# Moving the store and reload of normalised rows from ScalarE to GpSimd in the first phase, with GpSimd's group loop unrolled

A Trainium2 kernel in raw Bass, reviewed for correctness before it was run.

## The reference

~~~python
import numpy as np
import jax
import jax.numpy as jnp
def _softmax(x, axis=-1):
    return jax.nn.softmax(x, axis=axis)
def _gelu(x):
    return jax.nn.gelu(x, approximate=True)
def _silu(x):
    return jax.nn.silu(x)
def _sigmoid(x):
    return jax.nn.sigmoid(x)
def _layernorm(x, axis=-1, eps=1e-05):
    m = jnp.mean(x, axis=axis, keepdims=True)
    v = jnp.var(x, axis=axis, keepdims=True)
    return (x - m) / jnp.sqrt(v + eps)
def _scatter_add(tgt, idx, src, axis=0):
    return tgt.at[idx].add(src)
def _segment_sum(src, seg, n):
    return jax.ops.segment_sum(src, seg, n)
kernel_name = 'mk_adj_resnorm_d2_adj_r2_09e47f'
def setup_inputs(seed: int=0):
    np.random.seed(seed)
    _w = jnp.asarray
    def _rec_inputs():
        import jax
        import jax.numpy as jnp
        _gk = jax.random.key(seed)
        x = 0.5001 + 0.2887 * jax.random.normal(jax.random.fold_in(_gk, 1), (8192, 64), jnp.float32)
        _a = jax.random.bernoulli(jax.random.fold_in(_gk, 2), 0.000488281, (8192, 8192))
        _a = jnp.logical_or(_a, jnp.swapaxes(_a, -1, -2))
        _a = jnp.logical_or(_a, jnp.eye(8192, dtype=bool))
        _af = _a.astype(jnp.float32)
        _af = _af * jax.random.uniform(jax.random.fold_in(_gk, 3), (8192, 8192), jnp.float32, 0.05, 1)
        adj = _af
        return (x, adj)
    x, adj = _rec_inputs()
    def _L0_gnn_setup():
        import jax, jax.numpy as jnp
        import numpy as np
        N = 5000
        DIM = 64
        F_CONST = 1.0
        B_CONST = 0.1
        R_CONST = 0.01
        key = jax.random.key(seed)
        k1, k2 = jax.random.split(key)
        t = jnp.zeros((1,), dtype=jnp.float32)
        x = jax.random.uniform(k1, (N, DIM), dtype=jnp.float32)
        A = jax.random.uniform(k2, (N, N), dtype=jnp.float32)
        return {'t': t, 'x': x, 'A': A}
    _L0_gnn_all = _L0_gnn_setup()
    _L0_gnn_in = {k: v for k, v in _L0_gnn_all.items() if k in ('t',)}
    del _L0_gnn_all
    def _L1_gnn_setup():
        import jax, jax.numpy as jnp
        import numpy as np
        N = 4096
        H = 64
        ALPHA = 0.2
        NEG_INF = -9000000000000000.0
        def gru_cell(x, h, w_ih, w_hh, b_ih, b_hh):
            gi = x @ w_ih.T + b_ih
            gh = h @ w_hh.T + b_hh
            ir, iz, inn = jnp.split(gi, 3, axis=1)
            hr, hz, hn = jnp.split(gh, 3, axis=1)
            r = jax.nn.sigmoid(ir + hr)
            z = jax.nn.sigmoid(iz + hz)
            n = jnp.tanh(inn + r * hn)
            return (1.0 - z) * n + z * h
        def gat(h, node_adj, edge_adj, W, a):
            hw = h @ W
            h_plus = (node_adj > 0).astype(hw.dtype) @ hw
            h_minus = (node_adj < 0).astype(hw.dtype) @ hw
            e_plus = jax.nn.leaky_relu(jnp.concatenate([h_plus, h_minus], axis=1) @ a, ALPHA)
            e_minus = jax.nn.leaky_relu(jnp.concatenate([h_minus, h_plus], axis=1) @ a, ALPHA)
            att = jnp.where(edge_adj > 0, e_plus, NEG_INF)
            att = jnp.where(edge_adj < 0, e_minus, att)
            att = jax.nn.softmax(att, axis=1)
            return att * edge_adj @ hw
        key = jax.random.key(seed)
        ks = jax.random.split(key, 12)
        f32 = jnp.float32
        inp = {'h': jax.random.normal(ks[0], (N, H), f32), 'node_adj': jax.random.normal(ks[1], (N, N), f32), 'edge_adj': jax.random.normal(ks[2], (N, N), f32), 'W_gat': jax.random.normal(ks[3], (H, H), f32) * (1.414 * np.sqrt(6.0 / (2 * H))), 'a_gat': jax.random.normal(ks[4], (2 * H, 1), f32) * (1.414 * np.sqrt(6.0 / (2 * H + 1))), 'w_ih_e': jax.random.normal(ks[5], (3 * H, 2 * H), f32) * 0.01, 'w_hh_e': jax.random.normal(ks[6], (3 * H, H), f32) * 0.01, 'b_ih_e': jnp.zeros((3 * H,), f32), 'b_hh_e': jnp.zeros((3 * H,), f32), 'w_ih_n': jax.random.normal(ks[7], (3 * H, H), f32) * 0.01, 'w_hh_n': jax.random.normal(ks[8], (3 * H, H), f32) * 0.01, 'b_ih_n': jnp.zeros((3 * H,), f32), 'b_hh_n': jnp.zeros((3 * H,), f32)}
        return inp
    _L1_gnn_all = _L1_gnn_setup()
    _L1_gnn_in = {k: v for k, v in _L1_gnn_all.items() if k in ('W_gat', 'a_gat', 'w_ih_e', 'w_hh_e', 'b_ih_e', 'b_hh_e', 'w_ih_n', 'w_hh_n', 'b_ih_n', 'b_hh_n')}
    del _L1_gnn_all
    return {'x': x, 'adj': adj, 'L0_gnn_t': _L0_gnn_in['t'], 'L1_gnn_W_gat': _L1_gnn_in['W_gat'], 'L1_gnn_a_gat': _L1_gnn_in['a_gat'], 'L1_gnn_w_ih_e': _L1_gnn_in['w_ih_e'], 'L1_gnn_w_hh_e': _L1_gnn_in['w_hh_e'], 'L1_gnn_b_ih_e': _L1_gnn_in['b_ih_e'], 'L1_gnn_b_hh_e': _L1_gnn_in['b_hh_e'], 'L1_gnn_w_ih_n': _L1_gnn_in['w_ih_n'], 'L1_gnn_w_hh_n': _L1_gnn_in['w_hh_n'], 'L1_gnn_b_ih_n': _L1_gnn_in['b_ih_n'], 'L1_gnn_b_hh_n': _L1_gnn_in['b_hh_n']}
def reference(x, adj, L0_gnn_t, L1_gnn_W_gat, L1_gnn_a_gat, L1_gnn_w_ih_e, L1_gnn_w_hh_e, L1_gnn_b_ih_e, L1_gnn_b_hh_e, L1_gnn_w_ih_n, L1_gnn_w_hh_n, L1_gnn_b_ih_n, L1_gnn_b_hh_n):
    import jax
    import jax.numpy as jnp
    def _L0_gnn_ref(t, x, A):
        import jax, jax.numpy as jnp
        import numpy as np
        N = 5000
        DIM = 64
        F_CONST = 1.0
        B_CONST = 0.1
        R_CONST = 0.01
        Ax = A @ x
        outer = R_CONST * jnp.sum(x * Ax, axis=1, keepdims=True)
        return F_CONST - B_CONST * x - outer
    def _L1_gnn_ref(h, node_adj, edge_adj, W_gat, a_gat, w_ih_e, w_hh_e, b_ih_e, b_hh_e, w_ih_n, w_hh_n, b_ih_n, b_hh_n):
        import jax, jax.numpy as jnp
        import numpy as np
        N = 4096
        H = 64
        ALPHA = 0.2
        NEG_INF = -9000000000000000.0
        def gru_cell(x, h, w_ih, w_hh, b_ih, b_hh):
            gi = x @ w_ih.T + b_ih
            gh = h @ w_hh.T + b_hh
            ir, iz, inn = jnp.split(gi, 3, axis=1)
            hr, hz, hn = jnp.split(gh, 3, axis=1)
            r = jax.nn.sigmoid(ir + hr)
            z = jax.nn.sigmoid(iz + hz)
            n = jnp.tanh(inn + r * hn)
            return (1.0 - z) * n + z * h
        def gat(h, node_adj, edge_adj, W, a):
            hw = h @ W
            h_plus = (node_adj > 0).astype(hw.dtype) @ hw
            h_minus = (node_adj < 0).astype(hw.dtype) @ hw
            e_plus = jax.nn.leaky_relu(jnp.concatenate([h_plus, h_minus], axis=1) @ a, ALPHA)
            e_minus = jax.nn.leaky_relu(jnp.concatenate([h_minus, h_plus], axis=1) @ a, ALPHA)
            att = jnp.where(edge_adj > 0, e_plus, NEG_INF)
            att = jnp.where(edge_adj < 0, e_minus, att)
            att = jax.nn.softmax(att, axis=1)
            return att * edge_adj @ hw
        d_node = jnp.diag(node_adj)
        d_edge = jnp.diag(edge_adj)
        A_node = node_adj - jnp.diag(d_node)
        A_edge = edge_adj - jnp.diag(d_edge)
        node_support = jnp.concatenate([(A_node > 0).astype(h.dtype) @ h, (A_node < 0).astype(h.dtype) @ h], axis=1)
        edge_output = gru_cell(node_support, h, w_ih_e, w_hh_e, b_ih_e, b_hh_e)
        edge_support = gat(h, A_node, A_edge, W_gat, a_gat)
        node_output = gru_cell(edge_support, h, w_ih_n, w_hh_n, b_ih_n, b_hh_n)
        return d_edge[:, None] * edge_output + d_node[:, None] * node_output
    x = _layernorm(x + _L0_gnn_ref(L0_gnn_t, x, adj), axis=-1)
    x = _layernorm(x + _L1_gnn_ref(x, adj, adj, L1_gnn_W_gat, L1_gnn_a_gat, L1_gnn_w_ih_e, L1_gnn_w_hh_e, L1_gnn_b_ih_e, L1_gnn_b_hh_e, L1_gnn_w_ih_n, L1_gnn_w_hh_n, L1_gnn_b_ih_n, L1_gnn_b_hh_n), axis=-1)
    return x
_drawn_inputs = setup_inputs
def setup_inputs(seed=0):
    import zlib
    import numpy as np
    out = dict(_drawn_inputs(seed))
    spreads = {'L1_gnn_b_ih_e': (0.0, 0.36),
     'L1_gnn_b_hh_e': (0.0, 0.701),
     'L1_gnn_b_ih_n': (0.0, 0.4),
     'L1_gnn_b_hh_n': (0.0, 0.697)}
    factors = {'L1_gnn_W_gat': 6.741,
     'L1_gnn_w_hh_e': 6.071,
     'L1_gnn_w_ih_n': 6.818,
     'L1_gnn_w_hh_n': 6.075}
    for name, (base, spread) in spreads.items():
        noise = np.random.default_rng([zlib.crc32(name.encode()), seed]).standard_normal(out[name].shape)
        drawn = base * np.exp(spread * noise) if base else spread * noise
        out[name] = jnp.asarray(drawn.astype(out[name].dtype))
    for name, factor in factors.items():
        out[name] = (out[name] * factor).astype(out[name].dtype)
    return out
~~~

## The kernel before

This version passed the check below.

Parts that the change does not touch are left out, as marked.

~~~python
from contextlib import ExitStack
import concourse.bass as bass
from concourse import mybir
P = 128
Q = 32
G = P // Q
BANK = 512
D = 64
EPS = 1e-5
ALPHA = 0.2
NEG_INF = -9000000000000000.0
F_CONST, B_CONST, R_CONST = 1.0, 0.1, 0.01
ALU = mybir.AluOpType
ACT = mybir.ActivationFunctionType
F32 = mybir.dt.float32
BF16 = mybir.dt.bfloat16
F32R = mybir.dt.float32r
U32 = mybir.dt.uint32
I32 = mybir.dt.int32
AX = mybir.AxisListType.X
def carry(eng, s_carry):
    eng.sem_inc(s_carry, 1)
# ... lines 23 to 29 left out
def build_gnn(nc, x, adj, w_gat, a_gat, w_ih_e, w_hh_e, b_ih_e, b_hh_e, w_ih_n, w_hh_n, b_ih_n, b_hh_n, out):
    N = adj.shape[0]
    GQ = N // G
    C = GQ // Q
    NB = N // P
    assert N % 8192 == 0 and x.shape[1] == D
    STRIP = 4 * BANK
    SPT = N // STRIP
    RING = 8
    TPB = RING // SPT
    LNG = 8
    GROUPS = C // LNG
    GC = C // 2
    XG = C // 4
    K = N // BANK
    UC = 16
    SLOTS = 4
    HC = 4
    RH = BANK // Q // 2
    U = 2 * (C // UC)
    MS = 4
    H = 2 * U
    RB = BANK // Q
    scratch = nc.dram_tensor("h_rows", (N, D), F32, kind="Internal").ap()
    stack = ExitStack()
    def sem(name):
        return stack.enter_context(nc.semaphore(name))
    def keep(name, shape, dt):
        return stack.enter_context(nc.sbuf_tensor(name, shape, dt))
    with stack:
# ... lines 60 to 65 left out
        ps = stack.enter_context(nc.psum_tensor("ps", [P, 8, BANK], F32))
# ... lines 67 to 83 left out
        not_diag = keep("not_diag", [P, K + U // 2 - 1, Q], F32)
        power = keep("power", [P, LNG], F32)
        keep_x = keep("keep_x", [P, 1], F32)
        lsum = keep("lsum", [P, 4, LNG], F32)
        count = keep("count", [P, C], F32)
        some = keep("some", [P, C], F32)
# ... lines 90 to 101 left out
        ls = keep("ls", [P, 4, 4], F32)
        xn = final[:, :, :].rearrange("p a m -> p (a m)").rearrange("p (c d) -> p c d", d=D)
        x2 = mask[:, :, :, :].rearrange("p s c i -> p (s c i)")
        slot_view = [at[:, i, :, :].rearrange("p c i -> p (c i)") for i in range(4)]
# ... lines 106 to 109 left out
        wihn = slot_view[2][0:D, 2 * D:5 * D].rearrange("p (t d) -> p t d", d=D)
        sq = slot_view[3][:, 0:LNG * D].rearrange("p (c d) -> p c d", d=D)
        outer = slot_view[3][:, 512:512 + C * SPT].rearrange("p (c s) -> p c s", s=SPT)
        rowsign = slot_view[3][:, 1024:1024 + C * SPT].rearrange("p (c s) -> p c s", s=SPT)
# ... lines 114 to 123 left out
        s_nd = sem("not_diag_made")
        s_scr, s_scr_last = sem("h_stored"), sem("h_last_stored")
        s_hk, s_hk_last = [sem("h_back_even"), sem("h_back_odd")], sem("h_last_back")
        s_hi = [sem("high_first_half"), sem("high_second_half")]
        s_lo = [sem("low_first_half"), sem("low_second_half")]
# ... lines 129 to 134 left out
def one_pass(nc, b):
# ... lines 136 to 138 left out
    full = Full(nc, b)
    with nc.Block() as block:
        @block.sync
        def _(sp):
# ... lines 143 to 160 left out
        def _(dve):
            first.vector(dve)
            fast.vector(dve)
            compare(nc, dve, b, fast)
    with nc.Block() as block:
        @block.sync
        def _(sp):
            with sp.If(sp.value_load(flag[0:1, 0:1], min_val=0, max_val=1) > 0):
                full.sync(sp)
        @block.gpsimd
        def _(pool):
            with pool.If(pool.value_load(flag[0:1, 0:1], min_val=0, max_val=1) > 0):
                full.gpsimd(pool)
        @block.scalar
        def _(act):
            with act.If(act.value_load(flag[0:1, 0:1], min_val=0, max_val=1) > 0):
                full.scalar(act)
        @block.tensor
        def _(pe):
            with pe.If(pe.value_load(flag[0:1, 0:1], min_val=0, max_val=1) > 0):
                full.tensor(pe)
        @block.vector
        def _(dve):
            with dve.If(dve.value_load(flag[0:1, 0:1], min_val=0, max_val=1) > 0):
                full.vector(dve)
def load_unit(eng, b, prefix, k, v, groups=(0, 1, 2, 3)):
# ... lines 187 to 189 left out
    for g in groups:
        eng.dma_start(
            raw[Q * g:Q * g + Q, :, :],
            b["adj"][bass.ds(k * BANK + rows * (RH * Q), RH * Q),
                     GQ * g + UC * Q * wide:GQ * g + UC * Q * (wide + 1)].rearrange(
                "(f ii) m -> ii f m", ii=Q)).then_inc(b["s_raw"][prefix][slot], 16)
# ... lines 196 to 202 left out
def h_rows(b, grp):
    return b["scratch"][P * b["LNG"] * grp:P * b["LNG"] * (grp + 1), :]
def wait_half_back(eng, b, half):
    eng.wait_ge(b["s_hk"][half], 16 * (G - half))
    if half == 1:
        eng.wait_ge(b["s_hk_last"], 16)
def store_rows(eng, b, s_ln, grp, stored):
    LNG = b["LNG"]
    eng.wait_ge(s_ln, grp + 1)
    eng.dma_start(h_rows(b, grp).rearrange("(c p) d -> p c d", p=P),
                  b["xn"][:, LNG * grp:LNG * (grp + 1), :]).then_inc(stored, 16)
def rows_back(eng, b, grp, back):
    g, half, GC = grp // 2, grp % 2, b["GC"]
    eng.dma_start(b["hk"][Q * g:Q * g + Q, GC * half:GC * (half + 1), :],
# ... lines 217 to 236 left out
class First:
    SEMS = (
        "constants_made ident_made two_made weights_loaded diagonal_loaded biases_made weights_transposed "
        "weights_kept weight_products xt_transposed high_ready low_ready pair_ready gram_ready gram_free "
        "signs_summed vector_chain pool_chain row_shift_ready rows_shifted row_mean_ready squares_ready "
        "variance_ready rstd_ready signs_counted ln_done")
    def __init__(self, nc, b):
        self.nc, self.b = nc, b
        self.s = {n: b["sem"](n) for n in self.SEMS.split()}
        self.s_x = [b["sem"](f"x_loaded{i}") for i in range(4)]
        self.s_strip = [b["sem"](f"strip_loaded{i}") for i in range(b["RING"])]
        self.UNITS = b["LNG"] * b["SPT"]
    def load_x(self, eng, part):
        b = self.b
        cs = slice(part * b["C"] // 4, (part + 1) * b["C"] // 4)
        eng.dma_start(b["xn"][:, cs, :], b["x"].rearrange("(c p) d -> p c d", p=P)[:, cs, :]).then_inc(self.s_x[part], 16)
    def sync(self, sp):
        nc, b, s = self.nc, self.b, self.s
# ... lines 255 to 257 left out
        def load(tile, strip, slot):
            sp.dma_start(b["ring"][:, slot, :], adj[bass.ds(P * tile, P), STRIP * strip:STRIP * (strip + 1)]
                         ).then_inc(self.s_strip[slot], 16)
        for part in range(4):
            sp.wait_ge(self.s_x[part], 16)
        for slot in range(RING):
            load(slot // SPT, slot % SPT, slot)
        with nc.allow_non_contiguous_dma(reason="the diagonal, once"):
            sp.dma_start(b["dnat"][:, :], adj.rearrange("i j -> (i j)")[0:N * N:N + 1].rearrange(
                "(b p) -> p b", p=P)).then_inc(s["diagonal_loaded"], 16)
        with sp.Fori(1, C // TPB) as body:
            for slot in range(RING):
                sp.wait_ge(s["gram_free"], 2 + (body - 1) * RING + slot + 1)
# ... lines 271 to 278 left out
    def load_weights(self, pool):
        nc, b, s_w, wstage = self.nc, self.b, self.s["weights_loaded"], self.b["wstage"]
        gate_view = "(t n) k -> n t k"
        pool.dma_start(wstage[0:D, 0, :], b["w_gat"]).then_inc(s_w, 16)
        for dup in range(2):
            for m in range(2):
                pool.dma_start(wstage[0:D, 2 + 6 * m + dup:2 + 6 * m + 6:2, :],
                               b["w_ih_e"].rearrange(gate_view, t=3)[:, :, D * m:D * m + D]).then_inc(s_w, 16)
        pool.dma_start(wstage[0:D, 14:20:2, :], b["w_hh_e"].rearrange(gate_view, t=3)).then_inc(s_w, 16)
        pool.dma_start(wstage[0:D, 15:20:2, :], b["w_hh_n"].rearrange(gate_view, t=3)).then_inc(s_w, 16)
        pool.dma_start(wstage[0:D, 20:23, :], b["w_ih_n"].rearrange(gate_view, t=3)).then_inc(s_w, 16)
        with nc.allow_non_contiguous_dma(reason="a few hundred floats, once"):
            pool.dma_start(b["a12"][:, :], b["a_gat"].rearrange("(m d) o -> d (m o)", m=2)).then_inc(s_w, 16)
            for half, (ih, hh) in enumerate(((b["b_ih_e"], b["b_hh_e"]), (b["b_ih_n"], b["b_hh_n"]))):
                for which, vec in enumerate((ih, hh)):
                    pool.dma_start(b["bias"][D * half:D * half + D, which, :],
                                   vec.rearrange("(t n) -> n t", t=3)).then_inc(s_w, 16)
    def gpsimd(self, pool):
        nc, b, s = self.nc, self.b, self.s
        ident, pick, two, power, keep_x, sq, lsum = (b[n] for n in "ident pick two power keep_x sq lsum".split())
        LNG, XG, GC, GROUPS = b["LNG"], b["XG"], b["GC"], b["GROUPS"]
        wide = [P, LNG, D]
        nc.gpsimd.memset(ident[:], 0.0).then_inc(s["ident_made"], 1)
        nc.gpsimd.memset(b["one"][:], 1.0).then_inc(s["constants_made"], 1)
        nc.gpsimd.memset(power[:], -0.5).then_inc(s["constants_made"], 1)
        nc.gpsimd.memset(keep_x[:], 1.0 - B_CONST).then_inc(s["constants_made"], 1)
        nc.gpsimd.memset(pick[:], 0.0).then_inc(s["constants_made"], 1)
        pool.wait_ge(s["ident_made"], 1)
        nc.gpsimd.affine_select(out=ident[:], in_=ident[:], compare_op=ALU.not_equal, fill=1.0,
                                base=0, pattern=[[-1, P]], channel_multiplier=1).then_inc(s["ident_made"], 1)
        self.load_weights(pool)
        pool.wait_ge(s["ident_made"], 2)
        nc.gpsimd.tensor_scalar(b["ones"][:, :], ident[:, :], 0.0, 1.0, ALU.mult, ALU.add).then_inc(s["constants_made"], 1)
        pool.wait_ge(s["constants_made"], 5)
        nc.gpsimd.affine_select(out=pick[:], in_=pick[:], compare_op=ALU.not_equal, fill=1.0,
                                base=0, pattern=[[0, 1]], channel_multiplier=1).then_inc(s["constants_made"], 1)
        pool.wait_ge(s["constants_made"], 6)
        nc.gpsimd.memset(two[:], 0.0).then_inc(s["two_made"], 1)
        for half in range(2):
            pool.wait_ge(s["two_made"], half + 1)
            nc.gpsimd.affine_select(out=two[:], in_=two[:], compare_op=ALU.not_equal, fill=1.0,
                                    base=-D * half, pattern=[[-1, D]], channel_multiplier=1).then_inc(s["two_made"], 1)
        pool.wait_ge(s["two_made"], 3)
        make_not_diag(nc, pool, b)
        pool.wait_ge(s["xt_transposed"], XG)
        with pool.Fori(0, GROUPS - 1) as grp:
            chain = Chain(pool, s["pool_chain"], grp * 3)
            hg = b["xn"][:, bass.ds(grp * LNG, LNG), :]
            chain.after(nc.gpsimd.tensor_tensor(out=sq, in0=hg, in1=keep_x[:, 0:1].unsqueeze(2).to_broadcast(wide),
                                                op=ALU.mult))
            pool.wait_ge(s["row_shift_ready"], grp + 1)
            nc.gpsimd.tensor_tensor(out=sq, in0=sq, in1=lsum[:, 1, :].unsqueeze(2).to_broadcast(wide),
                                    op=ALU.add).then_inc(s["rows_shifted"], 1)
            pool.wait_ge(s["row_mean_ready"], grp + 1)
            carry(pool, b["s_carry"])
            chain.after(nc.gpsimd.tensor_tensor(out=hg, in0=sq, in1=lsum[:, 1, :].unsqueeze(2).to_broadcast(wide),
                                                op=ALU.subtract))
            carry(pool, b["s_carry"])
            nc.gpsimd.tensor_tensor(out=sq, in0=hg, in1=hg, op=ALU.mult).then_inc(s["squares_ready"], 1)
            pool.wait_ge(s["variance_ready"], grp + 1)
            chain.after(nc.gpsimd.tensor_tensor(out=lsum[:, 3, :], in0=lsum[:, 2, :], in1=power[:, 0:LNG],
                                                op=ALU.pow))
            carry(pool, b["s_carry"])
            nc.gpsimd.tensor_tensor(out=hg, in0=hg, in1=lsum[:, 3, :].unsqueeze(2).to_broadcast(wide),
                                    op=ALU.mult).then_inc(s["ln_done"], 1)
    def last_power(self, pool):
        nc, b, s = self.nc, self.b, self.s
        pool.wait_ge(s["variance_ready"], b["GROUPS"])
        nc.gpsimd.tensor_tensor(out=b["lsum"][:, 3, :], in0=b["lsum"][:, 2, :], in1=b["power"][:, 0:b["LNG"]],
                                op=ALU.pow).then_inc(s["rstd_ready"], 1)
    def first_low(self, pool):
        nc, b = self.nc, self.b
        pool.wait_ge(b["s_hi"][0], 2)
        nc.gpsimd.tensor_tensor(out=b["parts"][:, 0:b["GC"], 1, :], in0=b["hk"][:, 0:b["GC"], :],
                                in1=b["parts"][:, 0:b["GC"], 0, :].bitcast(F32),
                                op=ALU.subtract).then_inc(b["s_lo"][0], 1)
    def count_rows(self, pool):
        nc, b, s = self.nc, self.b, self.s
        count, some, off, zeros, s_counts = b["count"], b["some"], b["off"], b["zeros"], b["s_counts"]
        pool.wait_ge(b["s_dsign"], 1)
        pool.wait_ge(s["signs_counted"], b["GROUPS"])
        nc.gpsimd.tensor_tensor(out=count[:, :], in0=count[:, :], in1=b["dsign"][:, :],
                                op=ALU.subtract).then_inc(s_counts, 1)
        pool.wait_ge(s_counts, 1)
        nc.gpsimd.tensor_scalar(some[:, :], count[:, :], 0.0, None, ALU.is_gt).then_inc(s_counts, 1)
        pool.wait_ge(s_counts, 2)
        nc.gpsimd.tensor_scalar(off[:, :], some[:, :], -1.0, -NEG_INF, ALU.add, ALU.mult).then_inc(s_counts, 1)
        nc.gpsimd.tensor_scalar(zeros[:, :], count[:, :], -1.0, float(b["N"]), ALU.mult, ALU.add).then_inc(s_counts, 1)
    def scalar(self, act):
        nc, b, s, ps = self.nc, self.b, self.s, self.b["ps"]
        x2, pair, signs, ring, rowsign = (b[n] for n in "x2 pair signs ring rowsign".split())
        LNG, SPT, RING, GROUPS, XG = (b[n] for n in "LNG SPT RING GROUPS XG".split())
        for part in range(2, 4):
            self.load_x(act, part)
        for q in range(XG):
            act.wait_ge(s["xt_transposed"], q + 1)
            nc.scalar.copy(x2[:, BANK * q:BANK * (q + 1)], ps[:, q % 4, :]).then_inc(s["high_ready"], 1)
        def make_pair(tile):
            if tile >= 2:
                act.wait_ge(s["gram_ready"], (tile - 1) * SPT)
            cols = slice(tile * P, tile * P + P)
            lo, hi = slice(0, D), slice(D, P)
            to = pair[:, tile % 2, :, :]
            nc.scalar.copy(to[:, 0, :], x2[:, cols].bitcast(F32)).then_inc(s["pair_ready"], 1)
            nc.scalar.copy(to[lo, 1, :], x2[hi, cols].bitcast(F32)).then_inc(s["pair_ready"], 1)
            nc.scalar.copy(to[hi, 1, :], x2[lo, cols].bitcast(F32)).then_inc(s["pair_ready"], 1)
        act.wait_ge(s["low_ready"], XG)
        make_pair(0)
        wT, wie, whh, w2, wihn, va, w_edge, w_node = (b[n] for n in "wT wie whh w2 wihn va w_edge w_node".split())
        kept = s["weights_kept"]
        act.wait_ge(s["weights_transposed"], 1)
        nc.scalar.copy(wT[:, 0, :], ps[0:D, 4, 0:D]).then_inc(kept, 1)
        nc.scalar.copy(wT[:, 1, :], ps[0:D, 4, 0:D]).then_inc(kept, 1)
        nc.scalar.copy(wie[:, :, :, :].rearrange("p m t d -> p (m t d)"), ps[:, 5, 0:6 * D]).then_inc(kept, 1)
        nc.scalar.copy(whh[:, :, :].rearrange("p t (e d) -> p (t e) d", e=2),
                       ps[0:D, 6, 0:6 * D].rearrange("p (t d) -> p t d", d=D)).then_inc(kept, 1)
        nc.scalar.copy(wihn[:, :, :], ps[0:D, 4, D:4 * D].rearrange("p (t d) -> p t d", d=D)).then_inc(kept, 1)
        act.wait_ge(s["weight_products"], 1)
        nc.scalar.copy(va[:, 0, :], ps[:, 7, 0:2]).then_inc(kept, 1)
        nc.scalar.copy(va[:, 1, 0:1], ps[:, 7, 1:2]).then_inc(kept, 1)
        nc.scalar.copy(va[:, 1, 1:2], ps[:, 7, 0:1]).then_inc(kept, 1)
        nc.scalar.copy(w2[D:P, :, :], ps[D:P, 7, D:4 * D].rearrange("p (t d) -> p t d", d=D)).then_inc(kept, 1)
        act.wait_ge(kept, 9)
        nc.scalar.copy(w_edge[0:D, :, :], wie[0:D, 0, 0:2, :]).then_inc(kept, 1)
        nc.scalar.copy(w_edge[D:P, :, :], whh[:, 0:2, 0:D]).then_inc(kept, 1)
        nc.scalar.copy(w_node[0:D, :, :], whh[:, 0:2, D:2 * D]).then_inc(kept, 1)
        nc.scalar.copy(w_node[D:P, :, :], w2[D:P, 0:2, :]).then_inc(kept, 1)
        row_signs = rowsign.rearrange("p c s -> p (c s)")
        for unit in range(GROUPS * self.UNITS):
            grp, i = divmod(unit, self.UNITS)
            act.wait_ge(self.s_strip[unit % RING], (unit // RING + 1) * 16)
            if unit >= 2:
                act.wait_ge(s["signs_summed"], unit - 1)
            nc.scalar.activation(signs[:, unit % 2, :], ring[:, unit % RING, :], ACT.Sign,
                                 accum_out=row_signs[:, unit:unit + 1]).then_inc(s["signs_summed"], 1)
            tile = unit // SPT + 1
            if unit % SPT == 1 and tile < GROUPS * LNG:
                make_pair(tile)
            if grp and i == 14:
                store_rows(act, b, s["ln_done"], grp - 1, b["s_scr"])
            if grp and i == 24:
                act.wait_ge(b["s_scr"], 16 * grp)
                rows_back(act, b, grp - 1, b["s_hk"][(grp - 1) % 2])
            done = unit - (GROUPS * self.UNITS - RING)
            if done in (3, 5, 7):
                self.first_unit(act, done // 2 - 1)
        self.first_unit(act, b["SLOTS"] - 1)
        act.wait_ge(s["diagonal_loaded"], 16)
        nc.scalar.activation(b["dsign"][:, :], b["dnat"][:, :], ACT.Sign).then_inc(b["s_dsign"], 1)
    def first_unit(self, act, u):
        strips = self.UNITS * self.b["GROUPS"] - self.b["RING"] + 2 * (u + 1)
        act.wait_ge(self.s["signs_summed"], strips)
        act.wait_ge(self.s["gram_free"], 2 + strips)
        load_unit(act, self.b, "f_", 0, u, (2, 3))
    def high(self, act, half):
        nc, b = self.nc, self.b
        wait_half_back(act, b, half)
        for q in (2 * half, 2 * half + 1):
            cs = slice(q * b["C"] // 4, (q + 1) * b["C"] // 4)
            nc.scalar.copy(b["parts"][:, cs, 0, :], b["hk"][:, cs, :]).then_inc(b["s_hi"][half], 1)
    def tensor(self, pe):
        nc, b, s, ps = self.nc, self.b, self.s, self.b["ps"]
        ident, xn, wstage, wT, x2, pair = (b[n] for n in "ident xn wstage wT x2 pair".split())
        XG, SPT, TPB, RING, STRIP, C = (b[n] for n in "XG SPT TPB RING STRIP C".split())
        pe.wait_ge(s["ident_made"], 2)
        for q in range(XG):
            if q % (XG // 4) == 0:
                pe.wait_ge(self.s_x[q // (XG // 4)], 16)
            if q >= 4:
                pe.wait_ge(s["low_ready"], q - 3)
            for i in range(4):
                for half in range(2):
                    last = nc.tensor.matmul(ps[D * half:D * half + D, q % 4, P * i:P * i + P],
                                            xn[:, 4 * q + i, :], ident[:], start=True, stop=True,
                                            skip_group_check=True)
            last.then_inc(s["xt_transposed"], 1)
        pe.wait_ge(s["weights_loaded"], 16 * 13)
        id64 = ident[0:D, 0:D]
        nc.tensor.transpose(ps[0:D, 4, 0:D], wstage[0:D, 0, :], id64)
        for t in range(3):
            nc.tensor.transpose(ps[0:D, 4, D * (t + 1):D * (t + 2)], wstage[0:D, 20 + t, :], id64)
        for o in range(6):
            nc.tensor.transpose(ps[:, 5, D * o:D * o + D],
                                wstage[0:D, 2 + 2 * o:4 + 2 * o, :].rearrange("p a d -> p (a d)"), id64)
        for o in range(6):
            last = nc.tensor.transpose(ps[0:D, 6, D * o:D * o + D], wstage[0:D, 14 + o, :], id64)
        last.then_inc(s["weights_transposed"], 1)
        pe.wait_ge(s["weights_kept"], 5)
# ... lines 467 to 470 left out
        pe.wait_ge(s["low_ready"], XG)
        with pe.Fori(0, C // TPB) as body:
            for t in range(TPB):
                pe.wait_ge(s["pair_ready"], (body * TPB + t) * 3 + 3)
# ... lines 475 to 485 left out
    def vector(self, dve):
        nc, b, s, ps = self.nc, self.b, self.s, self.b["ps"]
        x2, ring, bias, brz, bhn = (b[n] for n in "x2 ring bias brz bhn".split())
        RING, GROUPS, XG, C = b["RING"], b["GROUPS"], b["XG"], b["C"]
# ... lines 490 to 505 left out
        AT = {1: self.shift, 5: self.mean, 9: self.variance}
        def group(grp, first):
            chain = None if first else Chain(dve, s["vector_chain"], (grp - 1) * 3)
            for i in range(self.UNITS):
                if not first and i in AT:
                    AT[i](dve, grp - 1, chain)
                unit = grp * self.UNITS + i
# ... lines 513 to 515 left out
                nc.vector.scalar_tensor_tensor(
                    out=gram, in0=ring[:, i % RING, :], scalar=1.0, in1=gram, op0=ALU.mult, op1=ALU.mult,
                    accum_out=flat[:, bass.ds(unit, 1)]).then_inc(s["gram_free"], 1)
            assert first or chain.n == 3
        group(0, True)
        with dve.Fori(1, GROUPS) as grp:
            group(grp, False)
        self.chain = Chain(dve, s["vector_chain"], (GROUPS - 1) * 3)
    def outer_sum(self, dve, grp, chain):
        nc, b = self.nc, self.b
        at = bass.ds(grp * b["LNG"], b["LNG"])
        dve.wait_ge(self.s["gram_free"], 2 + (grp + 1) * self.UNITS)
        chain.after(nc.vector.tensor_reduce(b["lsum"][:, 0, :], b["outer"][:, at, :], AX, ALU.add))
        return nc.vector.tensor_scalar(b["lsum"][:, 1, :], b["lsum"][:, 0, :], -R_CONST, F_CONST, ALU.mult, ALU.add)
    def count_signs(self, dve, grp):
        nc, b = self.nc, self.b
        at = bass.ds(grp * b["LNG"], b["LNG"])
        dve.wait_ge(self.s["signs_summed"], (grp + 1) * self.UNITS)
        nc.vector.tensor_reduce(b["count"][:, at], b["rowsign"][:, at, :], AX, ALU.add).then_inc(self.s["signs_counted"], 1)
# ... lines 535 to 549 left out
    def last_group(self):
        b = self.b
        return b["xn"][:, b["C"] - b["LNG"]:b["C"], :], [P, b["LNG"], D]
    def last_mean(self, dve):
        nc, b, chain = self.nc, self.b, self.chain
        hg, wide = self.last_group()
        lsum, sq, grp = b["lsum"], b["sq"], b["GROUPS"] - 1
        chain.after(self.outer_sum(dve, grp, chain))
        chain.after(nc.vector.scalar_tensor_tensor(
            out=sq, in0=hg, scalar=1.0 - B_CONST, in1=lsum[:, 1, :].unsqueeze(2).to_broadcast(wide),
            op0=ALU.mult, op1=ALU.add))
        chain.after(nc.vector.tensor_reduce(lsum[:, 0, :], sq, AX, ALU.add))
        chain.after(nc.vector.tensor_scalar(lsum[:, 1, :], lsum[:, 0, :], 1.0 / D, None, ALU.mult))
    def last_variance(self, dve):
        nc, b, chain = self.nc, self.b, self.chain
        hg, wide = self.last_group()
        lsum, sq, grp = b["lsum"], b["sq"], b["GROUPS"] - 1
        chain.after(nc.vector.tensor_tensor(out=hg, in0=sq, in1=lsum[:, 1, :].unsqueeze(2).to_broadcast(wide),
                                            op=ALU.subtract))
        chain.after(nc.vector.tensor_tensor(out=sq, in0=hg, in1=hg, op=ALU.mult))
        chain.after(nc.vector.tensor_reduce(lsum[:, 0, :], sq, AX, ALU.add))
        nc.vector.tensor_scalar(lsum[:, 2, :], lsum[:, 0, :], 1.0 / D, EPS, ALU.mult,
                                ALU.add).then_inc(self.s["variance_ready"], 1)
        self.count_signs(dve, grp)
        dve.wait_ge(self.s["signs_counted"], b["GROUPS"])
    def last_rows(self, dve):
        nc, b = self.nc, self.b
        hg, wide = self.last_group()
        dve.wait_ge(self.s["rstd_ready"], 1)
        dve.wait_ge(self.s["signs_counted"], b["GROUPS"])
        nc.vector.tensor_tensor(out=hg, in0=hg, in1=b["lsum"][:, 3, :].unsqueeze(2).to_broadcast(wide),
                                op=ALU.mult).then_inc(self.s["ln_done"], 1)
    def second_low(self, dve):
        nc, b = self.nc, self.b
# ... lines 584 to 597 left out
def no_diagonal(nc, pool, b, prefix, k, u):
    U, UC, RH, SLOTS = b["U"], b["UC"], b["RH"], b["SLOTS"]
    start = (u % 2) * RH * Q
    raw = unit_view(b, u % SLOTS)[:, start:start + Q]
    diag = bass.AP(tensor=raw.tensor, offset=raw.offset, ap=[list(raw.ap[0]), [UC * Q + Q, RH], [1, Q]])
    pool.wait_ge(b["s_raw"][prefix][u % SLOTS], (k * (U // SLOTS) + u // SLOTS + 1) * (16 * G))
    carry(pool, b["s_carry"])
    return nc.gpsimd.tensor_tensor(
        out=diag, in0=diag,
        in1=b["not_diag"][:, bass.ds(k + (U // 2 - 1 - u // 2), 1), :].to_broadcast([P, RH, Q]), op=ALU.mult)
ACC_T, ACC_S, ACC_C = 0, 1, 2
R, Z, IN, HN, MISC = 3, 4, 5, 6, 7
class Fast:
    SEMS = (
# ... lines 612 to 620 left out
    def sync(self, sp):
        b, s, U, K = self.b, self.s, self.U, self.K
        slots = b["SLOTS"]
        def store(k):
            sp.wait_ge(s["result_ready"], k + 1)
            sp.dma_start(b["out"][bass.ds(k * BANK, BANK), :].rearrange("(b p) d -> p b d", p=P),
                         b["yo"]).then_inc(s["stored"], 16)
        def block(k, first, old):
            for u in range(slots if first else 0, U):
                sp.wait_ge(s["turned"], k * (2 * U) + freed(u))
                load_unit(sp, b, "f_", k, u, (0, 1))
                if old is not None and u == slots:
                    store(old)
        block(0, True, None)
        block(1, False, None)
        with sp.Fori(2, K) as k:
            block(k, False, k - 2)
        store(K - 2)
        store(K - 1)
        sp.wait_ge(s["stored"], 16 * (K + 1))
    def gpsimd(self, pool):
# ... lines 642 to 646 left out
        def rows(k):
            pool.wait_ge(s["rows_used"], k + 1)
            pool.dma_start(b["stage"][:, :, :], b["scratch"][bass.ds(k * BANK, BANK), :].rearrange(
                "(b p) d -> p b d", p=P)).then_inc(s["staged_loaded"], 16)
        def block(k, prev):
            for u in range(self.U):
                no_diagonal(nc, pool, b, "f_", k, u).then_inc(s["diagonal_out"], 1)
                if prev is None and u == 0:
                    self.first.first_low(pool)
                if prev is None and u == 1:
                    pool.wait_ge(b["s_scr_last"], 16)
                    rows_back(pool, b, last, b["s_hk_last"])
                if prev is not None and u == 0:
                    rows(prev)
        last = b["GROUPS"] - 1
        self.first.last_power(pool)
        store_rows(pool, b, self.first.s["ln_done"], last, b["s_scr_last"])
        block(0, None)
        self.first.count_rows(pool)
        pool.wait_ge(b["s_scr"], 16 * last)
        with pool.Fori(1, self.K) as k:
            block(k, k - 1)
            power(k - 1)
        rows(self.K - 1)
        power(self.K - 1)
    def vector(self, dve):
        nc, b, s, ps = self.nc, self.b, self.s, self.b["ps"]
        H, HC, RH = self.H, b["HC"], b["RH"]
# ... lines 675 to 678 left out
        CHAIN = 19
        def of(table, k):
            return b[table][:, bass.ds(k * 4, 4)]
        def turn(k, half, first):
            n = k * H + half
            pair, rows = half // 2, half % 2
            v = 2 * (pair // 2) + rows
            if pair % 2 == 0:
                dve.wait_ge(s["diagonal_out"], k * self.U + v + 1)
            if not (first and half < 4):
                dve.wait_ge(s["weighed_done"], n - rows - 2)
                dve.wait_ge(s["mask_ready"], n - rows - 2)
# ... lines 691 to 764 left out
        AT = {4: (added_sum,), 5: (weighed_sum,), 6: (softmax,), 7: (probabilities,), 10: (scale,), 12: (reset,),
              13: (update,), 15: (residual,), 16: (variance,)}
        SEAM = {0: (self.first.last_mean, self.first.last_variance, self.first.last_rows), 8: (self.first.second_low,)}
        def block(k, prev, old):
            c = None if prev is None else Chain(dve, s["chain"], prev * CHAIN)
            for half in range(H + 1):
                for step in SEAM.get(half, ()) if prev is None else ():
                    step(dve)
                if old is not None and half == 1:
                    result(old)
                for step in AT.get(half, ()) if c is not None else ():
                    step(prev, c)
                if k is not None and half < H:
                    turn(k, half, prev is None)
            assert c is None or c.n == CHAIN, c.n
        dve.sem_inc(s["y_read"], 1)
        dve.sem_inc(s["rows_used"], 1)
        dve.sem_inc(s["stored"], 16)
        dve.wait_ge(self.first.s["signs_summed"], self.first.UNITS * b["GROUPS"])
        dve.wait_ge(self.first.s["gram_free"], 2 + self.first.UNITS * b["GROUPS"])
        block(0, None, None)
        block(1, 0, None)
        with dve.Fori(2, self.K) as k:
            block(k, k - 1, k - 2)
        block(None, self.K - 1, self.K - 2)
        result(self.K - 1)
    def scalar(self, act):
        nc, b, s, ps = self.nc, self.b, self.s, self.b["ps"]
        H, U, MS, RH = self.H, self.U, b["MS"], b["RH"]
        lo, hi = slice(0, D), slice(D, P)
        def sign(k, half, first, last):
            n = k * H + half
            act.wait_ge(s["turned"], n + 1)
            if not (first and half < MS):
                act.wait_ge(s["added_done"], n - half % 2 - 2)
            cols = slice(RH * Q * (half % 2), RH * Q * (half % 2 + 1))
            nc.scalar.activation(
                pair_view(b["mask"], half // 2)[:, :, cols], pair_view(b["at"], half // 2)[:, :, cols].bitcast(U32),
                ACT.Sign, accum_out=b["seen"][:, bass.ds(n, 1)]).then_inc(s["mask_ready"], 1)
            u = 2 * (half // 4 + 2) + half % 2
            if half % 4 >= 2 and (u < U or not last):
                load_unit(act, b, "f_", k + u // U, u % U, (2, 3))
        def weighed_copies(k):
# ... lines 808 to 834 left out
        AT = {1: (weighed_copies,), 2: (added_low,), 6: (exps,), 7: (state_in,), 11: (gates,), 12: (new,)}
        def block(k, first, prev, last):
            for half in range(H + 1):
                if prev is not None:
                    for step in AT.get(half, ()):
                        step(prev)
                if first and half in (0, 7):
                    self.first.high(act, 1 if half else 0)
                if k is not None and half < H:
                    sign(k, half, first, last)
        block(0, True, None, False)
        with act.Fori(1, self.K - 1) as k:
            block(k, False, k - 1, False)
        block(self.K - 1, False, self.K - 2, True)
        block(None, False, self.K - 1, True)
    def tensor(self, pe):
        nc, b, s, ps = self.nc, self.b, self.s, self.b["ps"]
        H, HC, MS = self.H, b["HC"], b["MS"]
# ... lines 853 to 856 left out
        def weigh(k, half, first):
            if half == 0 and not first:
                pe.wait_ge(s["weighed_copied"], 2 * k)
            if first and half in (0, H // 2):
                wait_half_back(pe, b, half // (H // 2))
            pe.wait_ge(s["turned"], k * H + half - half % 2 + 2)
# ... lines 863 to 867 left out
        def add(k, half, first):
            if half == 0 and not first:
                pe.wait_ge(s["added_low_copied"], k)
                pe.wait_ge(s["summed"], k)
            if first and half in (0, H // 2):
                pe.wait_ge(b["s_lo"][half // (H // 2)], 1 + half // (H // 2))
            pe.wait_ge(s["mask_ready"], k * H + half - half % 2 + 2)
# ... lines 875 to 916 left out
        AT = {1: (small,), 2: (turn_h,), 3: (spread,), 4: (gates,), 6: (back,)}
# ... lines 918 to 926 left out
        block(0, True, None)
        with pe.Fori(1, self.K) as k:
            block(k, False, k - 1)
        block(None, False, self.K - 1)
class Full:
    SEMS = (
# ... lines 933 to 944 left out
    def each_block(self, eng, body):
        body(0, True)
        with eng.Fori(1, self.K) as k:
            body(k, False)
    def sync(self, sp):
        b, s, U = self.b, self.s, self.U
        slots = b["SLOTS"]
        for u in range(U):
            if u >= slots:
                sp.wait_ge(s["turned"], 4 * (u // 2 - 1))
            load_unit(sp, b, "g_", 0, u)
        with sp.Fori(1, self.K) as k:
            for u in range(U):
                sp.wait_ge(s["turned"], k * (2 * U) + 4 * (u // 2 - 1))
# ... lines 959 to 967 left out
    def vector(self, dve):
        nc, b, s, ps = self.nc, self.b, self.s, self.b["ps"]
        H, HC, RB, N = self.H, b["HC"], b["RB"], self.N
        hi = slice(D, P)
        CHAIN = 32
# ... lines 973 to 1069 left out
        def norm(k, c):
# ... lines 1071 to 1073 left out
            nc.vector.tensor_tensor(
                out=y, in0=ps[:, MISC, 0:4 * D].rearrange("p (b d) -> p b d", d=D),
                in1=b["dnat"][:, bass.ds(k * 4, 4)].unsqueeze(2).to_broadcast(wide), op=ALU.mult).then_inc(s["y_read"], 1)
            dve.wait_ge(s["y_read"], k + 2)
            nc.vector.tensor_tensor(out=y, in0=y, in1=b["nat"][:, :, :],
# ... lines 1079 to 1104 left out
    def scalar(self, act):
# ... lines 1106 to 1109 left out
        def body(k, first):
            if first:
                act.wait_ge(b["s_scr"], 16 * b["GROUPS"])
            else:
                act.wait_ge(s["ht_turned"], k)
# ... lines 1115 to 1146 left out
    def tensor(self, pe):
        nc, b, s, ps = self.nc, self.b, self.s, self.b["ps"]
        H, HC = self.H, b["HC"]
# ... lines 1150 to 1224 left out
_INS = ["x", "adj", "L1_gnn_W_gat", "L1_gnn_a_gat", "L1_gnn_w_ih_e", "L1_gnn_w_hh_e", "L1_gnn_b_ih_e",
        "L1_gnn_b_hh_e", "L1_gnn_w_ih_n", "L1_gnn_w_hh_n", "L1_gnn_b_ih_n", "L1_gnn_b_hh_n"]
def kernel(**inputs):
# ... lines 1228 to 1233 left out
    for name in _INS:
        a = _np.ascontiguousarray(inputs[name])
        arrays[f"in_{name}"] = a
        args.append(nc.dram_tensor(f"in_{name}", a.shape, _mybir.dt.from_np(a.dtype), kind="ExternalInput").ap())
    shape = inputs["x"].shape
    out = nc.dram_tensor("out_0", shape, _mybir.dt.float32, kind="ExternalOutput").ap()
# ... lines 1240 to 1242 left out
~~~

## The change

After each group's layer norm, the rows must go to DRAM scratch and come back in the `hk` layout. The change lets GpSimd, which finishes the rows, issue both DMAs itself as soon as `ln_done` is raised. ScalarE then no longer pauses in its sign stream at units 14 and 24 of each group after the first. The group loop becomes a Python loop, so the slices and semaphore values are constants.

~~~diff
--- before.py
+++ after.py
@@ -320,11 +320,11 @@
                                     base=-D * half, pattern=[[-1, D]], channel_multiplier=1).then_inc(s["two_made"], 1)
         pool.wait_ge(s["two_made"], 3)
         make_not_diag(nc, pool, b)
         pool.wait_ge(s["xt_transposed"], XG)
-        with pool.Fori(0, GROUPS - 1) as grp:
+        for grp in range(GROUPS - 1):
             chain = Chain(pool, s["pool_chain"], grp * 3)
-            hg = b["xn"][:, bass.ds(grp * LNG, LNG), :]
+            hg = b["xn"][:, LNG * grp:LNG * (grp + 1), :]
             chain.after(nc.gpsimd.tensor_tensor(out=sq, in0=hg, in1=keep_x[:, 0:1].unsqueeze(2).to_broadcast(wide),
                                                 op=ALU.mult))
             pool.wait_ge(s["row_shift_ready"], grp + 1)
             nc.gpsimd.tensor_tensor(out=sq, in0=sq, in1=lsum[:, 1, :].unsqueeze(2).to_broadcast(wide),
@@ -340,8 +340,11 @@
                                                 op=ALU.pow))
             carry(pool, b["s_carry"])
             nc.gpsimd.tensor_tensor(out=hg, in0=hg, in1=lsum[:, 3, :].unsqueeze(2).to_broadcast(wide),
                                     op=ALU.mult).then_inc(s["ln_done"], 1)
+            store_rows(pool, b, s["ln_done"], grp, b["s_scr"])
+            pool.wait_ge(b["s_scr"], 16 * (grp + 1))
+            rows_back(pool, b, grp, b["s_hk"][grp % 2])
     def last_power(self, pool):
         nc, b, s = self.nc, self.b, self.s
         pool.wait_ge(s["variance_ready"], b["GROUPS"])
         nc.gpsimd.tensor_tensor(out=b["lsum"][:, 3, :], in0=b["lsum"][:, 2, :], in1=b["power"][:, 0:b["LNG"]],
@@ -413,13 +416,8 @@
                                  accum_out=row_signs[:, unit:unit + 1]).then_inc(s["signs_summed"], 1)
             tile = unit // SPT + 1
             if unit % SPT == 1 and tile < GROUPS * LNG:
                 make_pair(tile)
-            if grp and i == 14:
-                store_rows(act, b, s["ln_done"], grp - 1, b["s_scr"])
-            if grp and i == 24:
-                act.wait_ge(b["s_scr"], 16 * grp)
-                rows_back(act, b, grp - 1, b["s_hk"][(grp - 1) % 2])
             done = unit - (GROUPS * self.UNITS - RING)
             if done in (3, 5, 7):
                 self.first_unit(act, done // 2 - 1)
         self.first_unit(act, b["SLOTS"] - 1)
~~~

## The check

The check is the build for the chip, then a run in the instruction-level simulator with its race detector on. The run must end, and the outputs must be finite and agree with the reference within bounds. The ways it can end:

A. it passes
B. a data race: two accesses to the same memory (SBUF, PSUM or DRAM) that nothing orders, a PSUM bank conflict among them
C. a semaphore race: a wait that different increments can meet, or an increment or clear that is not ordered with a wait and can change what the wait sees
D. deadlock or hang: instructions wait on each other for ever, whether the build finds the cycle, the simulator stops, or the run times out
E. NaN or inf turns up in an output or on the way
F. wrong values: finite, but they differ from the reference by more than the check allows
G. a read of memory that was never written or still holds another tile's data, or an access out of bounds
H. the build refuses the kernel: no space, an operand or instruction that the hardware rules do not allow, or a check of the builder such as low-precision accumulation
I. the chip stops the program with an error

## The review, before the run

For N = 8192: C = 64, SPT = 4, LNG = 8, GROUPS = 8, UNITS = 32. The new loop covers groups 0 to 6; group 7 keeps its own path.

**Counts, safe.** `s_scr` gets 7 × 16 = 112. GpSimd waits at `16 * (grp + 1)` before the next store, so only one store is in flight. The later `pool.wait_ge(b["s_scr"], 16 * last)` asks for 112. `s_hk[0]` gets groups 0, 2, 4, 6 = 64 and `s_hk[1]` gets 1, 3, 5 = 48, which matches `16 * (G - half)`. The chain still has three steps per group with base `grp * 3`.

**Store and reload, safe.** The store waits for `ln_done` ≥ grp + 1, and the reload waits for the store. Group 7 already used the same DMA shapes from GpSimd. All new indices are Python integers.

**Deadlock, safe.** The added waits are on GpSimd's own arithmetic and DMAs. VectorE needs nothing more from GpSimd until the next group's shift.

**Reuse of `xn` (a view of `final`), safe.** `last_power` follows the loop's final `s_scr` wait in GpSimd's program, so `rstd_ready` tells VectorE that stores 0 to 6 have landed. ScalarE learns it in `high(act, 0)`: `s_hk[0]` = 64 includes group 6's reload, issued after `s_scr` reached 112.

**`hk` written earlier, probably safe.** Its declaration is not shown. If it overlays early weight staging, the order still runs through TensorE's gram products, VectorE and `variance_ready`.

**Orderings lost with ScalarE's waits.** The removed `store_rows(act, ...)` did more than store. In group 7 at i = 14 it made ScalarE wait for `ln_done` ≥ 7, which means GpSimd had finished all arithmetic of group 6. Every later `signs_summed` carried that fact, and `Fast.vector` opens with `dve.wait_ge(self.first.s["signs_summed"], self.first.UNITS * b["GROUPS"])`, i.e. 256. So VectorE used to enter `last_mean` ordered after GpSimd's group 6.

**`lsum[:, 2, :]`, least trusted.** GpSimd's group-6 `ALU.pow` reads `lsum[:, 2, :]` after `variance_ready` = 7. VectorE raises that value in group 7 at i = 9. VectorE writes the same bytes again in `last_variance`: `nc.vector.tensor_scalar(lsum[:, 2, :], lsum[:, 0, :], 1.0 / D, EPS, ...)`.

For earlier groups the write-after-read is closed by `squares_ready` of the next group, which GpSimd raises after the previous `pow`. The last group has no such handshake, because VectorE computes its own squares.

The visible waits of VectorE between the two accesses are on `gram_free`, `signs_summed` and its own chain. None now leads back to GpSimd after that `pow`:
- ScalarE waits on strips, `gram_ready`, `gram_free`, its own signs and the diagonal load.
- TensorE's visible gram wait is on `pair_ready`.
- Sync's visible wait is on `gram_free`.

`rstd_ready` is waited for only in `last_rows`, after the write. The `diagonal_out` waits in `turn` come later still.

In time the `pow` probably finishes about twenty strip units earlier, so the values should be right. A detector that works on ordering will still report the pair.

**Other `lsum` rows and `sq`, safe.** GpSimd's last reads of `lsum[:, 1, :]` and `sq` precede `squares_ready` = 7, which VectorE's `variance` should wait for. `lsum[:, 3, :]` is written only by GpSimd and read by VectorE after `rstd_ready`.

**Numerics and shapes.** The arithmetic is unchanged. Nothing new is read before it is written, and no new operand form appears.

The remaining doubt is whether a hidden line of `First.vector` or `Fast.vector` contains another wait on GpSimd.

A 0.23, B 0.67, C 0.03, D 0.02, E 0.01, F 0.01, G 0.01, H 0.01, I 0.01

Forecast: B.

## The result

The version failed with a data race.

~~~text
RaceCondition: Single-core race (core 0)
WRITE(lsum) without proper synchronization with prior op READ(lsum) which is Pool instruction #87, but this WRITE is only synchronized with Pool instructions through #86.
Prior Instruction I-539 :  PL TensorTensor wait:S[variance_ready]>=7 out=[dt.float32@lsum_set+24:[[32, 128], [1, 8]]] in=[dt.float32@lsum_set+16:[[32, 128], [1, 8]], dt.float32@power_set:[[8, 128], [1, 8]]] op=AluOpType.pow  update:S[pool_chain]++1
Current Instruction I-3490 : DVE TensorScalarPtr wait:S[vector_chain]>=29 out=[dt.float32@lsum_set+16:[[32, 128], [1, 8]]] in=[dt.float32@lsum_set:[[32, 128], [1, 8]], 0.015625, 0.00001] op0=AluOpType.mult reverse0=False op1=AluOpType.add reverse1=False apply_transpose=False is_tensor_scalar_addr=False is_scalar_tensor_tensor=False is_tensor_tensor_scan=False negate_second_output=False  update:S[variance_ready]++1
~~~

## The repair

A later version passed the same check. Against the failing version:

~~~diff
--- before.py
+++ after.py
@@ -546,18 +546,19 @@
         nc.vector.tensor_scalar(b["lsum"][:, 2, :], b["lsum"][:, 0, :], 1.0 / D, EPS, ALU.mult,
                                 ALU.add).then_inc(self.s["variance_ready"], 1)
     def last_group(self):
         b = self.b
         return b["xn"][:, b["C"] - b["LNG"]:b["C"], :], [P, b["LNG"], D]
     def last_mean(self, dve):
         nc, b, chain = self.nc, self.b, self.chain
         hg, wide = self.last_group()
         lsum, sq, grp = b["lsum"], b["sq"], b["GROUPS"] - 1
+        dve.wait_ge(self.s["ln_done"], grp)
         chain.after(self.outer_sum(dve, grp, chain))
         chain.after(nc.vector.scalar_tensor_tensor(
             out=sq, in0=hg, scalar=1.0 - B_CONST, in1=lsum[:, 1, :].unsqueeze(2).to_broadcast(wide),
             op0=ALU.mult, op1=ALU.add))
         chain.after(nc.vector.tensor_reduce(lsum[:, 0, :], sq, AX, ALU.add))
         chain.after(nc.vector.tensor_scalar(lsum[:, 1, :], lsum[:, 0, :], 1.0 / D, None, ALU.mult))
     def last_variance(self, dve):
         nc, b, chain = self.nc, self.b, self.chain
         hg, wide = self.last_group()
~~~

## Why

**The two accesses.** The prior operation is the `ALU.pow` of GpSimd's group loop. It waits for `variance_ready` ≥ 7. The loop waits for `grp + 1`, so this is group 6. It reads `lsum` at offset 16, which is row 2 (LNG = 8), and writes row 3.

The current operation is VectorE's last `tensor_scalar` in `last_variance`. It writes row 2 with the constants 1/64 and 1e-5. Its wait on `vector_chain` ≥ 29 counts out. The base is (8 − 1) · 3 = 21, then come two steps for the outer sum, three more in `last_mean` and three in `last_variance`.

**Why nothing orders them.** VectorE raises `variance_ready` to 7 at i = 9 of group 7, and the pow may then run. VectorE goes through the remaining strips and enters `last_mean` and `last_variance`. Its visible waits there are on `signs_summed`, `gram_free`, `signs_counted` and its own chain, and none of these follows GpSimd's pow any more.

The message says that VectorE is synchronized with Pool "only ... through #86", one instruction before the pow. In code order the instruction before the pow is the squares product, which raises `squares_ready`. That fits, although VectorE's wait on `squares_ready` is in lines left out.

For earlier groups, the next group's `squares_ready` comes after the previous pow and so protects row 2. In the last group VectorE computes its own squares, so that handshake is missing.

**What the change removed.** In the passing version, ScalarE ran `store_rows(act, b, s["ln_done"], grp - 1, b["s_scr"])` at i = 14. For group 7 this waited for `ln_done` ≥ 7, which GpSimd raises after the pow of group 6. The remaining signs came after that wait, and `Fast.vector` waits for all 256 of them in `signs_summed`. The store therefore also gave VectorE an indirect order behind the pow. The `s_scr` wait at i = 24 implied the same fact. Moving both to GpSimd removed the path, while the counts listed in the review still balanced.

**The repair.** One line is added: `dve.wait_ge(self.s["ln_done"], grp)` with grp = 7. It restores the old threshold, now waited for directly by VectorE. GpSimd raises the seventh `ln_done` with its final multiply of group 6, which reads the result of the pow, so the pow's read is over. VectorE's program then puts every later write, including the one in `last_variance`, behind it.

This is a true ordering and does not merely quiet the check. It cannot form a cycle, because VectorE raises the seventh `variance_ready` earlier in its own program and GpSimd needs nothing later from it to reach `ln_done` = 7.

The repair leaves the Python loop, the constant slices and the two moved DMAs as they are. The repaired version passes with them, so they are not at fault in themselves. The same wait placed just before the final `tensor_scalar` should also close this pair (not run).

**Not settled.** The failing run's message names one race. The passing repaired version shows that the check found nothing else once the wait was in. It does not show whether other pairs would have been reported in the failing version.

## On a chip

Harm on a chip is possible but unlikely: if GpSimd were late, the pow would read group 7's variances and group 6's rows would be scaled wrongly, with no error shown. By the code, VectorE still has 23 strips of 2048 columns (i = 9 to 31) and the steps before the write to work through, against a pow over 8 columns, so the read is probably long finished, though no semaphore enforces it. This rests on the code alone; no chip run is shown.

## The review in hindsight

The forecast was right, and so was the named pair: the review gave the group-6 `ALU.pow` reading `lsum[:, 2, :]` against the write in `last_variance`, which is exactly the tool's message.

The deciding step was to ask what the deleted lines ordered besides their own DMAs. The review noted that `store_rows(act, ...)` at i = 14 of group 7 made ScalarE wait for `ln_done` ≥ 7, and that the wait on 256 `signs_summed` passed this on to VectorE.

It then separated the earlier groups, protected by the next `squares_ready`, from the last one, which has no such handshake. It also noted that `rstd_ready` is waited for only after the write.

It kept likely timing apart from ordering: the pow was expected to finish early, and B was still chosen because no semaphore said so. No real flaw stands out. The remaining doubt, a possible wait in hidden lines, was stated as such, and the run showed that no hidden wait ordered the write behind the pow.

## What to carry to other kernels

When a wait is deleted or moved to another engine, list everything it ordered, including what later increments of that engine carried on to third engines. Balanced counts do not show that such an indirect order survives. Check the last trip of a pipelined loop separately: a buffer reuse that the next trip's handshake protects may have no such handshake when the tail is handled by different code. Where the order is needed, let the engine that overwrites the buffer wait for it directly.
